# A change to a kernel

A Trainium2 kernel in Tile for eight cores. Each change is traced through the code before it is run; then its result is given, and at the end why.

## The inputs

From the reference program:

~~~python
kernel_name = 'mk_pixart_resid_d1_seqx_r8_8ba66b'
~~~

The reference program's inputs, by name, type and shape, before any split over the cores:

~~~text
x: bfloat16 [128, 64, 128]
cond_1024: bfloat16 [128, 128]
ctx_1024: bfloat16 [128, 64, 128]
L0_xcond_attn1_wq: bfloat16 [128, 1024]
L0_xcond_attn1_wk: bfloat16 [128, 1024]
L0_xcond_attn1_wv: bfloat16 [128, 1024]
L0_xcond_attn1_wo: bfloat16 [1024, 128]
L0_xcond_attn1_bo: bfloat16 [128]
L0_xcond_attn2_wq: bfloat16 [128, 1024]
L0_xcond_attn2_wk: bfloat16 [128, 1024]
L0_xcond_attn2_wv: bfloat16 [128, 1024]
L0_xcond_attn2_wo: bfloat16 [1024, 128]
L0_xcond_attn2_bo: bfloat16 [128]
L0_xcond_ff_w1: bfloat16 [128, 1024]
L0_xcond_ff_b1: bfloat16 [1024]
L0_xcond_ff_w2: bfloat16 [512, 128]
L0_xcond_ff_b2: bfloat16 [128]
L0_xcond_norm1_w: bfloat16 [128, 256]
L0_xcond_norm1_b: bfloat16 [256]
L0_xcond_norm2_w: bfloat16 [128, 256]
L0_xcond_norm2_b: bfloat16 [256]
L0_xcond_norm3_w: bfloat16 [128, 256]
L0_xcond_norm3_b: bfloat16 [256]
L0_ffn_wqkv: bfloat16 [24, 128]
L0_ffn_w1: bfloat16 [8, 704, 128]
L0_ffn_w2: bfloat16 [8, 128, 352]
~~~

## The kernel

This version passes the check below.

~~~python
import numpy as np
import concourse.bass as bass
import concourse.tile as tile
from concourse import mybir
from concourse.kernels.custom_comms import mesh
dt = mybir.dt
A = mybir.AluOpType
AF = mybir.ActivationFunctionType
AX = mybir.AxisListType
F32, F32R, F16, BF16, U32 = dt.float32, dt.float32r, dt.float16, dt.bfloat16, dt.uint32
NG, NE, NF = 4, 8, 352
EPS = 1e-5
WARM, NSTT = 7, 0
START1, START2, START3, MSTART = 3, 6, 10, 22
ZMIN, ZMAX = 1e-20, 1e30
FO = (0, 128, 224)
def input_shard_spec():
    s = (("core_a", "core_b", "hbm"), None, None)
    return {"x": s, "ctx_1024": s, "cond_1024": s[:2]}
def kernel(tc, ins, outs):
    nc = tc.nc
    out = outs[0]
    W = {k[len("L0_xcond_"):]: v for k, v in ins.items() if k.startswith("L0_xcond_")}
    x, cond, ctx = ins["x"], ins["cond_1024"], ins["ctx_1024"]
    xf = x[:, :, :].rearrange("b s d -> (b s) d")
    cf = ctx[:, :, :].rearrange("b s d -> (b s) d")
    import contextlib
    st = contextlib.ExitStack()
    with st:
        cp = st.enter_context(tc.tile_pool(name="const", bufs=1))
        gp = st.enter_context(tc.tile_pool(name="grp", bufs=2))
        sp = st.enter_context(tc.tile_pool(name="small", bufs=3))
        pp = st.enter_context(tc.tile_pool(name="ps", bufs=8, space=bass.MemoryType.PSUM))
        def psum(name="ps"):
            side = name in ("nT", "m", "bad", "z")
            return pp.tile([128, 512], F32, name=name, tag="side" if side else "ps", bufs=2 if side else 6)
        def const(shape, dtype, name):
            return cp.tile(shape, dtype, name=name)
        x0 = const([128, 8, 128], BF16, "x0")
        xr = xf.rearrange("(t p) d -> p t d", p=128)
        nc.sync.dma_start(out=x0[:, :2], in_=xr[:, :2])
        condT = const([128, 16], BF16, "condT")
        nc.scalar.dma_start_transpose(out=condT[:], in_=cond[:, :])
        def wload(name, eng, shape=None, ap=None):
            t = const(shape or [128, 1024], BF16, name)
            eng.dma_start(out=t[:], in_=ap if ap is not None else W[name][:, :])
            return t
        nw, nb, wts, rows = {}, {}, {}, {}
        def load_norm(i, eng):
            nw[i] = wload(f"norm{i}_w", eng, [128, 256])
            nb[i] = wload(f"norm{i}_b", eng, [128, 2], W[f"norm{i}_b"][:].rearrange("(h p) -> p h", p=128))
        def load_row(nm, eng):
            rows[nm] = const([128, 128], BF16, "r" + nm)
            eng.dma_start(out=rows[nm][:], in_=W[nm][:].partition_broadcast(128))
        nw[1] = wload("norm1_w", nc.sync, [128, 256])
        nb[1] = wload("norm1_b", nc.scalar, [128, 2], W["norm1_b"][:].rearrange("(h p) -> p h", p=128))
        wvr = gp.tile([128, 2, 1024], BF16, name="wvr", tag="P")
        def load_attn(i, what):
            for c in what:
                if c == "v":
                    nc.sync.dma_start(out=wvr[:, i - 1], in_=W[f"attn{i}_wv"][:, :])
                elif c == "o":
                    wts["o", i] = wload(f"attn{i}_wo", nc.sync, [128, 8, 128], W[f"attn{i}_wo"][:, :].rearrange("(hp p) d -> p hp d", p=128))
                else:
                    wts[c, i] = wload(f"attn{i}_w{c}", nc.sync)
        load_attn(1, "k")
        load_attn(1, "q")
        load_attn(1, "v")
        nc.scalar.dma_start(out=x0[:, 2:], in_=xr[:, 2:])
        ctxT = const([128, 1024], BF16, "ctxT")
        KB = [const([128, 2, 8, 2, 64, 4], BF16, "KB0")]
        VB = [const([128, 2, 2, 4, 2, 64, 4], BF16, "VB0")]
        K2B = [KB[0][:, i].bitcast(F16) for i in range(2)]
        V2B = [VB[0][:, i].bitcast(F16) for i in range(2)]
        flat = lambda t: t[:].rearrange("p a b c k d -> p (a b c k d)").bitcast(F32)
        flat7 = lambda t: t[:].rearrange("p a b c d k e -> p (a b c d k e)").bitcast(F32)
        mhalf = const([128, 4], F32, "mhalf")
        nc.gpsimd.memset(mhalf[:], -0.5)
        io = sp.tile([128, 128], dt.int32, name="io", tag="ic", bufs=2)
        nc.gpsimd.iota(io[:], pattern=[[1, 128]], base=0, channel_multiplier=-1)
        ip = const([128, 1], dt.int32, "ip")
        nc.gpsimd.iota(ip[:], pattern=[[0, 1]], base=0, channel_multiplier=1)
        ic = sp.tile([128, 128], dt.int32, name="ic", tag="ic", bufs=2)
        nc.gpsimd.iota(ic[:], pattern=[[1, 128]], base=0, channel_multiplier=0)
        nc.vector.memset(flat(KB[0])[:, :2048], 0.0)
        ident = const([128, 128], F32, "ident")
        nc.vector.tensor_scalar(ident[:], io[:], 0, None, A.is_equal)
        nc.gpsimd.memset(flat(KB[0])[:, 2048:], 0.0)
        for i in range(WARM):
            wps = psum("warm")
            nc.tensor.matmul(wps[:], lhsT=KB[0][:, 0, 0].rearrange("p a k b -> p (a k b)")[:, :128],
                             rhs=KB[0][:, 0, 0].rearrange("p a k b -> p (a k b)"), start=True, stop=True)
        emb = {}
        def make_emb(i):
            if i > 1:
                yield
            ps = psum()
            for h in range(2):
                nc.tensor.matmul(ps[:, h * 16:h * 16 + 16], lhsT=nw[i][:, h * 128:h * 128 + 128], rhs=condT[:], start=True, stop=True)
            e = const([128, 2, 16], F32, f"emb{i}")
            b1 = const([128, 2], F32, f"embb{i}")
            nc.gpsimd.tensor_copy(b1[:], nb[i][:])
            nc.gpsimd.tensor_scalar(b1[:, 0:1], b1[:, 0:1], 1.0, None, A.add)
            for h in range(2):
                nc.vector.tensor_scalar(e[:, h, :], ps[:, h * 16:h * 16 + 16], b1[:, h:h + 1], None, A.add)
            emb[i] = e
            yield
        xl = const([128, 8, 128], F32, "xl")
        def ln_stats(src, tag="mv"):
            mv = sp.tile([128, 2, 2], F32, name="mv", tag=tag, bufs=6)
            for i in range(2):
                s6 = sp.tile([128, 6], F32, name="s6", tag="s6")
                nc.vector.bn_stats(s6[:], src(i))
                nc.vector.bn_aggr(mv[:, i, :], s6[:])
            return mv
        def power(mv, mul, add, name):
            ve = sp.tile([128, 2], F32, name="ve", tag="ve")
            nc.gpsimd.tensor_scalar(ve[:], mv[:, :, 1], mul, add, A.mult, A.add)
            rs = sp.tile([128, 2], F32, name=name, tag=name)
            nc.gpsimd.tensor_tensor(rs[:], ve[:], mhalf[:, :2], A.pow)
            return rs
        def normed(i, src, mv, rs, name):
            n = sp.tile([128, 128], F32, name=name, tag="nrm", bufs=4)
            nc.vector.tensor_scalar(n[:], src, mv[:, i, 0:1], rs[:, i:i + 1], A.subtract, A.mult)
            return n
        def transpose2(tiles):
            ps = psum("nT")
            for i, n in enumerate(tiles):
                nc.tensor.transpose(ps[:, i * 128:(i + 1) * 128], n[:], ident[:])
            return ps
        def adaln(g, which, ps):
            e = emb[which]
            sc = e[:, 0, g * 4:g * 4 + 4]
            sh = e[:, 1, g * 4:g * 4 + 4]
            v = lambda ap: ap.rearrange("p (b q) -> p b q", b=4)
            t1 = sp.tile([128, 256], F32, name="t1", tag="t1", bufs=2)
            nc.vector.tensor_tensor(v(t1[:]), v(ps[:, :256]), sc[:, :, None].to_broadcast([128, 4, 64]), A.mult)
            t2 = sp.tile([128, 256], F32, name="t2", tag="t2", bufs=2)
            nc.gpsimd.tensor_tensor(v(t2[:]), v(t1[:]), sh[:, :, None].to_broadcast([128, 4, 64]), A.add)
            hT = gp.tile([128, 2, 256], BF16, name="hT", tag="hT", bufs=4)
            st8["hT", which, g] = hT
            yield
            nc.scalar.copy(hT[:, 0, :], t2[:])
            nc.gpsimd.tensor_tensor(hT[:, 1, :], t2[:], hT[:, 0, :], A.subtract)
        def split(dst_hi, dst_lo, ps):
            nc.scalar.copy(dst_hi, ps)
            nc.vector.tensor_tensor(dst_lo, ps, dst_hi, A.subtract)
        def two(ap):
            return ap.rearrange("p (c q) -> p c q", c=2)
        wvp = {}
        def permute_wv(i, eng):
            wvp[i] = const([128, 2, 2, 64, 4], BF16, f"wvp{i}")
            wr = wvr[:, i - 1].rearrange("d (b a h x) -> d h b x a", b=2, a=4, h=2)
            for h2 in range(2):
                for hb in range(2):
                    eng.tensor_copy(wvp[i][:, h2, hb], wr[:, h2, hb])
        def wv_half(i, h2):
            return wvp[i][:, h2].rearrange("d b x a -> d (b x a)")
        def kperm(ap):
            return ap.rearrange("p c k b -> p c b k")
        def stat(ap):
            return ap.rearrange("p s k -> p (s k)")
        def residual_bias(g, row, extra=None):
            r = sp.tile([128, 2, 128], F32, name="resb", tag="resb", bufs=3)
            for i in range(2):
                t = g * 2 + i
                nc.gpsimd.tensor_tensor(r[:, i, :], xl[:, t, :], rows[row][:], A.add)
                if extra is not None:
                    nc.gpsimd.tensor_tensor(r[:, i, :], r[:, i, :], extra[:, t, :], A.add)
            return r
        st8 = {}
        late = []
        def flush():
            while late:
                late.pop()()
        def ln1(g):
            t0 = g * 2
            mv = ln_stats(lambda i: x0[:, t0 + i, :])
            r2 = power(mv, 1.0 + EPS, EPS * EPS, "r2")
            yield
            ns = [normed(i, x0[:, t0 + i, :], mv, r2, "n1") for i in range(2)]
            yield
            yield from adaln(g, 1, transpose2(ns))
            st8["mv", g] = mv
        def ln1b(g):
            t0 = g * 2
            mv = st8["mv", g]
            rs = power(mv, 1.0, EPS, "rs")
            yield
            for i in range(2):
                nc.gpsimd.tensor_scalar(xl[:, t0 + i, :], x0[:, t0 + i, :], mv[:, i, 0:1], rs[:, i:i + 1], A.subtract, A.mult)
            st8["res", 1, g] = residual_bias(g, "attn1_bo")
        def lnx(which, row, extra=None):
            def f(g):
                t0 = g * 2
                mv = ln_stats(lambda i: xl[:, t0 + i, :])
                rs = power(mv, 1.0, EPS, "rs")
                yield
                ns = [normed(i, xl[:, t0 + i, :], mv, rs, "n2") for i in range(2)]
                yield
                yield from adaln(g, which, transpose2(ns))
                yield
                st8["res", which, g] = residual_bias(g, row, extra)
            return f
        def kq(which, g):
            one = which == 1
            dt_ = BF16 if one else F16
            n = 2 if one else 1
            Q = gp.tile([128, n, 8, 256], dt_, name="Q", tag="Q")
            Ks = gp.tile([128, n, 8, 64, 4], dt_, name="Ks", tag="Ks", bufs=1)
            kb, vb = (KB[0], VB[0]) if one else (K2B[g % 2], V2B[g % 2])
            st8["qkv", which, g] = (Q, kb, vb)
            for dst, w in ((Ks, wts["k", which]), (Q, wts["q", which])):
                if dst is Q or one:
                    hT = st8["hT", which, g]
                    rhs = [hT[:, 0, :], hT[:, 1, :]]
                else:
                    rhs = [ctxT[:, g * 256:g * 256 + 256]]
                for c in range(4):
                    ps = psum("qk")
                    for k in range(2):
                        hp = 2 * c + k
                        for r, x_ in enumerate(rhs):
                            nc.tensor.matmul(ps[:, k * 256:(k + 1) * 256], lhsT=w[:, hp * 128:(hp + 1) * 128], rhs=x_,
                                             start=(r == 0), stop=(r == len(rhs) - 1))
                    parts = [dst[:, hl, 2 * c:2 * c + 2] for hl in range(n)]
                    src = two(ps[:])
                    if dst is Ks:
                        parts = [kperm(p) for p in parts]
                        src = ps[:].rearrange("p (c b k) -> p c b k", c=2, b=4)
                    if one:
                        split(*parts, src)
                    else:
                        nc.scalar.copy(parts[0], src)
                    if dst is Ks and c == 3:
                        for hl in range(n):
                            for h2 in range(2):
                                pr = slice(h2 * 64, h2 * 64 + 64)
                                nc.sync.dma_start(out=kb[pr, hl, :, h2] if one else kb[pr, :, h2], in_=Ks[pr, hl])
                    yield
        def vv(which, g):
            one = which == 1
            n = 2 if one else 1
            Vs = gp.tile([128, n, 2, 2, 2, 256], BF16 if one else F16, name="Vs", tag="Vs", bufs=1)
            vb = st8["qkv", which, g][2]
            for h2 in range(2):
                for i in range(2):
                    ps = psum("v")
                    for hl in range(n):
                        l = st8["hT", 1, g][:, hl, i * 128:(i + 1) * 128] if one else ctxT[:, g * 256 + i * 128:g * 256 + i * 128 + 128]
                        nc.tensor.matmul(ps[:], lhsT=l, rhs=wv_half(which, h2), start=(hl == 0), stop=(hl == n - 1))
                    if one:
                        split(Vs[:, 0, h2, i], Vs[:, 1, h2, i], two(ps[:]))
                    else:
                        nc.vector.tensor_copy(Vs[:, 0, h2, i], two(ps[:]))
                    yield
            def place():
                for j in range(2):
                    for h2 in range(2):
                        for hl in range(n):
                            dst = vb[h2 * 64:h2 * 64 + 64, hl, j, :, h2] if one else vb[h2 * 64:h2 * 64 + 64, j, :, h2]
                            nc.sync.dma_start(out=dst.rearrange("p c x a -> p c (x a)"),
                                              in_=Vs[j * 64:j * 64 + 64, hl, h2].rearrange("p i c x -> p (i c) x"))
            late.append(place)
        fin = const([128, 1032], BF16, "fin")
        fo = lambda t: slice(t * 128 + (8 if t > 1 else 0), t * 128 + (136 if t > 1 else 128))
        onesb = const([128, 1], BF16, "onesb")
        nc.gpsimd.memset(onesb[:], 1.0)
        def score(which, g, j):
            Q, kb, vb = st8["qkv", which, g]
            s = psum("s")
            b = slice(j * 64, j * 64 + 64)
            for hp in range(8):
                o = s[:, hp * 64:(hp + 1) * 64]
                if which == 1:
                    for n, (a, c) in enumerate(((0, 0), (0, 1), (1, 0))):
                        nc.tensor.matmul(o, lhsT=stat(kb[:, a, hp, :, :, j]), rhs=Q[:, c, hp, b], start=(n == 0), stop=(n == 2))
                else:
                    nc.tensor.matmul(o, lhsT=stat(kb[:, hp, :, :, j]), rhs=Q[:, 0, hp, b], start=True, stop=True)
            return s
        def pv(which, g, j, P):
            Q, kb, vb = st8["qkv", which, g]
            o = psum("o")
            for hp in range(8):
                rhs = P[:, j, hp * 64:(hp + 1) * 64]
                dst = o[:, hp * 64:(hp + 1) * 64]
                if which == 1:
                    for hl in range(2):
                        nc.tensor.matmul(dst, lhsT=stat(vb[:, hl, j % 2, j // 2 * 2 + hp // 4, :, :, hp % 4]), rhs=rhs, start=(hl == 0), stop=(hl == 1))
                else:
                    nc.tensor.matmul(dst, lhsT=stat(vb[:, j % 2, j // 2 * 2 + hp // 4, :, :, hp % 4]), rhs=rhs, start=True, stop=True)
            return o
        zr = const([128, 8, 32], F32, "zr")
        st8["exact"] = False
        def subtract_max(s, d):
            nc.vector.tensor_copy(d, s[:])
            mb = psum("mb")
            for c in range(4):
                cs = slice(c * 128, c * 128 + 128)
                tp = psum("tp")
                nc.tensor.transpose(tp[:, :128], d[:, cs], ident[:])
                m2 = sp.tile([128, 2], F32, name="m2", tag="ve")
                nc.vector.tensor_reduce(m2[:], tp[:, :128].rearrange("p (s k) -> p s k", s=2), AX.X, A.max)
                mw = sp.tile([128, 128], F32, name="mw", tag="nrm", bufs=4)
                nc.vector.tensor_copy(mw[:].rearrange("p (s k) -> p s k", s=2), m2[:, :, None].to_broadcast([128, 2, 64]))
                nc.tensor.matmul(mb[:, cs], lhsT=mw[:], rhs=ident[:], start=True, stop=True)
            nc.vector.tensor_tensor(d, d, mb[:], A.subtract)
            return d
        def check_sums():
            z = zr[:].rearrange("p i c -> p (i c)")
            lim = sp.tile([128, 2], F32, name="lim", tag="lim", bufs=1)
            nc.vector.tensor_reduce(lim[:, 0:1], z, AX.X, A.max)
            nc.vector.tensor_reduce(lim[:, 1:2], z, AX.X, A.min)
            ok = sp.tile([128, 2], F32, name="ok", tag="ok", bufs=1)
            nc.gpsimd.tensor_scalar(ok[:, 0:1], lim[:, 0:1], ZMAX, None, A.is_le)
            nc.gpsimd.tensor_scalar(ok[:, 1:2], lim[:, 1:2], ZMIN, None, A.is_ge)
            nc.gpsimd.tensor_tensor(ok[:, 0:1], ok[:, 0:1], ok[:, 1:2], A.mult)
            nc.gpsimd.tensor_scalar(fin[:, 256:264], ok[:, 0:1].to_broadcast([128, 8]), -1.0, 1.0, A.mult, A.add)
        def any_bad():
            ps = psum("bad")
            nc.tensor.matmul(ps[:1, :64], lhsT=onesb[:], rhs=allf[0][:, :, 256:264], start=True, stop=True)
            s_ = sp.tile([1, 1], F32, name="bs", tag="bs", bufs=1)
            nc.vector.tensor_reduce(s_[:], ps[:1, :64], AX.X, A.add)
            bi = sp.tile([1, 1], dt.int32, name="bi", tag="bi", bufs=1)
            nc.vector.tensor_scalar(bi[:], s_[:], 0.0, None, A.is_gt)
            return bi
        def scores(which, g, idx):
            e = gp.tile([128, 4, 512], F32R, name="e", tag="e")
            st8["e", which, g] = e
            exact = st8["exact"]
            zps = psum("z")
            def zmm(j):
                nc.tensor.matmul(zps[:], lhsT=selz[:, j, :], rhs=e[:, j, :], start=(j == 0), stop=(j == 3))
            for j in range(4):
                s = score(which, g, j)
                src = subtract_max(s, e[:, j, :].bitcast(F32)) if exact else s[:]
                nc.scalar.activation(e[:, j, :], src, AF.Exp, scale=0.125)
                if j:
                    zmm(j - 1)
                yield
            zmm(3)
            zs = sp.tile([8, 512], F32, name="zs", tag="zs", bufs=1)
            nc.scalar.copy(zs[:], zps[:8, :])
            nc.sync.dma_start(out=zr[:, idx, :], in_=zs[:].rearrange("r (c x) -> r c x", c=16))
            yield
        def values(which, g, idx):
            e = st8["e", which, g]
            zf = sp.tile([128, 32], F32, name="zf", tag="zf", bufs=2)
            zi = sp.tile([128, 2, 32], F32R, name="zi", tag="zi", bufs=2)
            nc.vector.reciprocal(zf[:], zr[:, idx, :])
            nc.vector.tensor_copy(zi[:, 0], zf[:])
            nc.vector.tensor_tensor(zi[:, 1], zf[:], zi[:, 0].bitcast(F32), A.subtract)
            r = rz[idx % 2]
            for h in range(2):
                nc.sync.dma_start(out=r[h * 8:h * 8 + 8, :].bitcast(F32).rearrange("r (c x) -> r c x", c=16), in_=zi[:, h].bitcast(F32))
            yield
            P = gp.tile([128, 4, 512], F16, name="P", tag="P")
            OT = gp.tile([128, 2, 8, 256], BF16, name="OT", tag="OT")
            def norm(j):
                rb = psum("rb")
                nc.tensor.matmul(rb[:], lhsT=selb[:, j, :], rhs=r[:], start=True, stop=True)
                nc.vector.tensor_tensor(P[:, j, :], e[:, j, :].bitcast(F32), rb[:], A.mult)
            def value(j):
                o = pv(which, g, j, P)
                ov = o[:].rearrange("p (h q) -> p h q", h=8)
                split(OT[:, 0, :, j * 64:j * 64 + 64], OT[:, 1, :, j * 64:j * 64 + 64], ov)
            def proj(i):
                ps = psum("y")
                w = wts["o", which]
                for hp in range(8):
                    for hl in range(2):
                        nc.tensor.matmul(ps[:, :128], lhsT=OT[:, hl, hp, i * 128:(i + 1) * 128], rhs=w[:, hp, :],
                                         start=(hp == 0 and hl == 0), stop=(hp == 7 and hl == 1))
                nc.vector.tensor_tensor(xl[:, g * 2 + i, :], ps[:, :128], st8["res", which, g][:, i, :], A.add)
            norm(0)
            norm(1)
            yield
            value(0)
            norm(2)
            yield
            value(1)
            norm(3)
            yield
            value(2)
            proj(0)
            yield
            value(3)
            yield
            proj(1)
        def ffn(g):
            t0 = g * 2
            hT, res = st8["hT", 3, g], st8["res", 3, g]
            Fh = gp.tile([128, 2, 4, 256], BF16, name="Fh", tag="P")
            ups, gls, fs = {}, {}, {}
            for s_ in range(6):
                c = s_
                if c < 4:
                    ps = ups[c] = psum("u")
                    for k in (1, 0):
                        for hl in range(2):
                            nc.tensor.matmul(ps[:, k * 256:(k + 1) * 256], lhsT=wts["ff1"][:, (k * 4 + c) * 128:(k * 4 + c + 1) * 128], rhs=hT[:, hl, :],
                                             start=(hl == 0), stop=(hl == 1))
                    gls[c] = sp.tile([128, 256], F32, name="gl", tag="gl", bufs=2)
                    nc.scalar.activation(gls[c][:], ps[:, 256:], AF.Gelu, bias=wts["fb"][:, 4 + c:5 + c])
                c = s_ - 2
                if 0 <= c < 4:
                    nc.scalar.copy(Fh[:, 0, c, :], fs[c][:])
                    (nc.gpsimd if c % 2 else nc.vector).tensor_tensor(Fh[:, 1, c, :], fs[c][:], Fh[:, 0, c, :], A.subtract)
                c = s_ - 1
                if 0 <= c < 4:
                    fs[c] = sp.tile([128, 256], F32, name="f32", tag="f32", bufs=2)
                    nc.vector.scalar_tensor_tensor(fs[c][:], ups[c][:, :256], wts["fb"][:, c:c + 1], gls[c][:], A.add, A.mult)
                yield
            for i in range(2):
                ps = psum("y")
                for c in range(4):
                    for hl in range(2):
                        nc.tensor.matmul(ps[:, :128], lhsT=Fh[:, hl, c, i * 128:(i + 1) * 128], rhs=wts["ff2"][:, c, :],
                                         start=(c == 0 and hl == 0), stop=(c == 3 and hl == 1))
                nc.vector.tensor_tensor(xl[:, t0 + i, :], ps[:, :128], res[:, i, :], A.add)
                yield
        hN = const([128, 2, 1024], BF16, "hN")
        sw = const([128, 8, 8], F16, "sw")
        def gate(g):
            t0 = g * 2
            mv = ln_stats(lambda i: xl[:, t0 + i, :])
            rs = power(mv, 1.0, EPS, "rs")
            yield
            ns = [normed(i, xl[:, t0 + i, :], mv, rs, "n4") for i in range(2)]
            gs = slice(g * 256, g * 256 + 256)
            yield
            ps = transpose2(ns)
            split(hN[:, 0, gs], hN[:, 1, gs], ps[:, :256])
            yield
            mp = psum("m")
            for i in range(2):
                for hl in range(2):
                    nc.tensor.matmul(mp[:, i * 32:i * 32 + 32], lhsT=hN[:, hl, g * 256 + i * 128:g * 256 + i * 128 + 128], rhs=wts["wg"][:],
                                     start=(hl == 0), stop=(hl == 1))
            yield
            m = sp.tile([128, 2, 32], F32, name="m", tag="m", bufs=2)
            nc.vector.tensor_copy(m[:], mp[:, :64].rearrange("p (i c) -> p i c", i=2))
            B4 = [128, 2, 8, 8]
            t4 = lambda nm: sp.tile(B4, F32, name=nm, tag="g" + nm, bufs=1)
            pr, tn, dn = t4("pr"), t4("tn"), t4("dn")
            nc.gpsimd.tensor_tensor(pr[:], m[:, :, 0:8][:, :, :, None].to_broadcast(B4), m[:, :, 8:16][:, :, None, :].to_broadcast(B4), A.mult)
            mx = sp.tile([128, 2, 8], F32, name="mx", tag="mx", bufs=2)
            nc.vector.tensor_reduce(mx[:], pr[:], AX.X, A.max)
            nc.gpsimd.tensor_tensor(pr[:], pr[:], mx[:, :, :, None].to_broadcast(B4), A.subtract)
            yield
            nc.scalar.activation(tn[:], pr[:], AF.Tanh, scale=0.5)
            nc.gpsimd.tensor_scalar(dn[:], tn[:], -1.0, 1.0, A.mult, A.add)
            yield
            nc.vector.reciprocal(dn[:], dn[:])
            nc.vector.scalar_tensor_tensor(tn[:], tn[:], 1.0, dn[:], A.add, A.mult)
            nc.gpsimd.tensor_tensor(dn[:], tn[:], m[:, :, 24:32][:, :, None, :].to_broadcast(B4), A.mult)
            yield
            zz = sp.tile([128, 2, 16], F32, name="zz", tag="zz", bufs=2)
            nc.vector.tensor_reduce(zz[:, :, :8], tn[:], AX.X, A.add)
            nc.vector.tensor_reduce(zz[:, :, 8:], dn[:], AX.X, A.add)
            nc.vector.reciprocal(zz[:, :, :8], zz[:, :, :8])
            lg = sp.tile([128, 2, 8], F32, name="lg", tag="lg", bufs=2)
            nc.vector.tensor_tensor(lg[:], zz[:, :, :8], zz[:, :, 8:], A.mult)
            m8 = sp.tile([128, 2, 8], F32, name="m8", tag="m8", bufs=2)
            i8 = sp.tile([128, 2, 8], U32, name="i8", tag="i8", bufs=2)
            for i in range(2):
                nc.vector.max(m8[:, i], lg[:, i])
                nc.vector.max_index(i8[:, i], m8[:, i], lg[:, i])
            yield
            i8f = sp.tile([128, 2, 2], F32, name="i8f", tag="i8f", bufs=2)
            nc.gpsimd.tensor_copy(i8f[:], i8[:, :, :2])
            sc = sp.tile([128, 2, 2], F32, name="sc", tag="sc", bufs=2)
            nc.gpsimd.tensor_tensor(sc[:, :, 0], m8[:, :, 0], m8[:, :, 1], A.subtract)
            nc.scalar.activation(sc[:, :, 1], sc[:, :, 0], AF.Tanh, scale=0.5)
            nc.gpsimd.tensor_scalar(sc[:, :, 0], sc[:, :, 1], 0.5, 0.5, A.mult, A.add)
            nc.gpsimd.tensor_scalar(sc[:, :, 1], sc[:, :, 1], -0.5, 0.5, A.mult, A.add)
            yield
            s1 = sp.tile([128, 2, 2, 8], F32, name="s1", tag="s1", bufs=2)
            for i in range(2):
                for k in range(2):
                    nc.gpsimd.tensor_scalar(s1[:, i, k, :], icf[:, :8], i8f[:, i, k:k + 1], sc[:, i, k:k + 1], A.is_equal, A.mult)
            nc.gpsimd.tensor_tensor(sw[:, t0:t0 + 2, :], s1[:, :, 0, :], s1[:, :, 1, :], A.add)
            yield
            st8["sw", g] = True
            if g < NSTT:
                return
            hs = gp.tile([128, 8, 256], BF16, name="hs", tag=("Q", "Q", "OT", "OT")[g])
            for e in range(0, NE, 2):
                ps = psum("sb")
                for k in range(2):
                    for i in range(2):
                        nc.tensor.matmul(ps[:, k * 256 + i * 128:k * 256 + i * 128 + 128],
                                         lhsT=sw[:, t0 + i, e + k:e + k + 1].to_broadcast([128, 128]), rhs=identb[:], start=True, stop=True)
                if e == 0:
                    yield
                sb = sp.tile([128, 512], F16, name="sb", tag="sb", bufs=2)
                nc.scalar.copy(sb[:], ps[:])
                nc.vector.tensor_tensor(hs[:, e:e + 2, :], two(sb[:]), hN[:, 0, gs][:, None, :].to_broadcast([128, 2, 256]), A.mult)
                yield
            st8["hs", g] = hs
        def moe(g):
            gs = slice(g * 256, g * 256 + 256)
            scaled = g >= NSTT
            py = [psum("ye") for i in range(2)] if scaled else None
            def down(e, Hs):
                pp_ = py or [psum("ye")] * 2
                for i in range(2):
                    t = g * 2 + i
                    dst = pp_[i][:, :128] if scaled else pp_[i][:, i * 128:(i + 1) * 128]
                    for c in range(3):
                        nc.tensor.matmul(dst, lhsT=Hs[:, c, i * 128:(i + 1) * 128], rhs=wts["w2"][:, c, e * 128:(e + 1) * 128],
                                         start=((e == 0 or not scaled) and c == 0), stop=((e == NE - 1 or not scaled) and c == 2))
                    if not scaled:
                        o = fin[:, fo(t)] if e == NE - 1 else xl[:, t, :]
                        nc.vector.scalar_tensor_tensor(o, dst, sw[:, t, e:e + 1], xl[:, t, :], A.mult, A.add)
            queue = []
            for e in range(NE):
                Hs = gp.tile([128, 3, 256], BF16, name="Hs", tag="Hs", bufs=6)
                for c in range(3):
                    ps = psum("ag")
                    for half, x_ in ((0, hN[:, 0, gs]), (1, st8["hs", g][:, e, :] if scaled else hN[:, 0, gs])):
                        o = e * 704 + half * 352 + FO[c]
                        nc.tensor.matmul(ps[:, half * 256:(half + 1) * 256], lhsT=wts["w1"][:, o:o + 128], rhs=x_, start=True, stop=True)
                    sa = sp.tile([128, 256], BF16, name="sa", tag="sa")
                    nc.scalar.activation(sa[:], ps[:, :256], AF.Silu)
                    nc.vector.tensor_tensor(Hs[:, c, :], ps[:, 256:], sa[:], A.mult)
                if st8.get(("sw", g)):
                    while queue:
                        down(*queue.pop(0))
                queue.append((e, Hs))
                assert len(queue) < 6
                yield
            while queue:
                down(*queue.pop(0))
            if scaled:
                for i in range(2):
                    t = g * 2 + i
                    nc.vector.tensor_tensor(fin[:, fo(t)], py[i][:, :128], xl[:, t, :], A.add)
            yield
        of = out[:, :, :].rearrange("b s d -> (b s) d").rearrange("(r t p) d -> p r t d", r=8, t=8, p=128)
        kf = KB[0][:].rearrange("p a b c k d -> p (a b c k d)")
        vf = VB[0][:].rearrange("p a b c d k e -> p (a b c d k e)")
        allf = {g: (vf if g else kf)[:, o:o + 8 * n].rearrange("p (r f) -> p r f", r=8)
                for g, o, n in ((0, 0, 264), (1, 0, 256), (2, 2048, 256), (3, 4096, 256))}
        def send(g):
            a = allf[g]
            mesh.tile_mesh_allgather_device(tc, a, fin[:, g * 256 + 8 * (g > 0):g * 256 + 264], "R p f -> S p R f",
                                            replica_groups=[list(range(8))])
            for i in range(2):
                eng = nc.sync if i else nc.scalar
                eng.dma_start(out=of[:, :, 2 * g + i], in_=a[:, :, i * 128:(i + 1) * 128])
        def run(gen, n=10 ** 6):
            for _ in range(n):
                if next(gen, "end") == "end":
                    return
        def sel(part, icf=None):
            if part == 0:
                ipf = const([128, 1], F32, "ipf")
                nc.vector.tensor_copy(ipf[:], ip[:])
                icf = const([128, 128], F32, "icf")
                nc.vector.tensor_copy(icf[:], ic[:])
                ph = const([128, 1], F32, "ph")
                nc.vector.tensor_scalar(ph[:], ipf[:], 64.0, None, A.is_ge)
                for j in range(4):
                    pj = const([128, 1], F32, f"pj{j}")
                    nc.vector.tensor_scalar(pj[:], ph[:], float(2 * j), None, A.add)
                    nc.vector.tensor_scalar(selz[:, j, :], icf[:], pj[:, 0:1], None, A.is_equal)
                st8["ipf"] = ipf
                return icf
            i7 = sp.tile([128, 1], dt.int32, name="i7", tag="i7", bufs=1)
            nc.vector.tensor_scalar(i7[:], ip[:], 7, None, A.bitwise_and)
            ip7 = st8["ip7"] = const([128, 1], F32, "ip7")
            nc.vector.tensor_copy(ip7[:], i7[:])
            ch = sp.tile([128, 128], F32, name="ch", tag="ch", bufs=1)
            nc.gpsimd.tensor_scalar(ch[:], icf[:], 64.0, None, A.is_ge)
            for j in range(4):
                cj = sp.tile([128, 128], F32, name=f"cj{j}", tag="cj", bufs=1)
                nc.gpsimd.tensor_scalar(cj[:], ch[:], float(2 * j), None, A.add)
                nc.gpsimd.tensor_scalar(selb[:, j, :], cj[:], st8["ip7"][:, 0:1], None, A.is_equal)
            for i in range(2):
                t = const([128, 512], F32R, f"rz{i}")
                nc.gpsimd.tensor_scalar(t[:].rearrange("p (a b) -> p a b", a=4), icf[:, None, :].to_broadcast([128, 4, 128]), 0.0, None, A.mult)
                rz.append(t)
        selz = const([128, 4, 128], F32R, "selz")
        selb = const([128, 4, 128], F32R, "selb")
        identb = const([128, 128], F16, "identb")
        rz = []
        man = contextlib.ExitStack()
        man.enter_context(tc.manual_schedule())
        l0, l1 = ln1(0), ln1(1)
        vbz = flat7(VB[0])
        zero_vb = lambda q: nc.gpsimd.memset(vbz[:, q * 1024:(q + 1) * 1024], 0.0)
        run(l0, 1)
        run(make_emb(1))
        zero_vb(0)
        run(l0, 2)
        run(l1, 1)
        icf = sel(0)
        run(l0)
        k0 = kq(1, 0)
        run(k0, 1)
        run(l1, 1)
        run(k0, 1)
        permute_wv(1, nc.gpsimd)
        run(k0, 2)
        run(l1, 1)
        load_row("attn1_bo", nc.sync)
        load_attn(1, "o")
        run(k0, 1)
        run(l1)
        run(k0)
        for q in range(1, 4):
            zero_vb(q)
        sel(1, icf)
        nc.gpsimd.tensor_copy(identb[:], ident[:])
        def loads(i):
            if i == 0:
                nc.sync.dma_start_transpose(out=ctxT[:], in_=cf)
                load_norm(2, nc.sync)
                load_row("attn2_bo", nc.sync)
                for c in "kvqo":
                    load_attn(2, c)
            elif i == 1:
                load_norm(3, nc.sync)
                load_row("ff_b2", nc.sync)
                wts["ff1"] = wload("ff_w1", nc.sync)
                ffb1 = wload("ff_b1", nc.sync, [128, 8], W["ff_b1"][:].rearrange("(c p) -> p c", p=128))
                wts["ff2"] = wload("ff_w2", nc.sync, [128, 4, 128], W["ff_w2"][:, :].rearrange("(c p) d -> p c d", p=128))
                wts["fbr"] = ffb1
            elif i == 2:
                wg = wts["wg"] = const([128, 32], BF16, "wg")
                for r in (0, 8):
                    nc.sync.dma_start_transpose(out=wg[:, 2 * r:2 * r + 16], in_=ins["L0_ffn_wqkv"][r:r + 16, :])
                wts["w1"] = const([128, NE * 704], BF16, "w1T")
                wts["w2"] = const([128, 3, NE * 128], BF16, "w2T")
            w1f = ins["L0_ffn_w1"][:, :, :].rearrange("e f d -> (e f) d")
            w2f = ins["L0_ffn_w2"][:, :, :].rearrange("e d f -> (e d) f")
            if i in (2, 3, 4, 5):
                q = i - 2
                nc.sync.dma_start_transpose(out=wts["w1"][:, q * 1408:(q + 1) * 1408], in_=w1f[q * 1408:(q + 1) * 1408, :])
            if i in (3, 4, 5):
                c = i - 3
                nc.sync.dma_start_transpose(out=wts["w2"][:, c, :], in_=w2f[:, FO[c]:FO[c] + 128])
            if i == 6:
                nc.gpsimd.memset(wts["w2"][:32, 2, :], 0.0)
        jobs = [(1, g) for g in range(4)] + [(2, g) for g in range(4)]
        lns = [ln1] * 4 + [lnx(2, "attn2_bo")] * 4 + [lnx(3, "ff_b2", x0)] * 4
        nil = lambda: iter(())
        old = nil()
        for i in range(8):
            S = scores(*jobs[i], i)
            V = vv(*jobs[i])
            K = kq(*jobs[i + 1]) if i < 7 else nil()
            L = lns[i + 2]((i + 2) % 4)
            if i == 1:
                run(make_emb(2))
                permute_wv(2, nc.gpsimd)
            if i == 2:
                run(make_emb(3))
                wts["fb"] = const([128, 8], F32, "fb")
                nc.gpsimd.tensor_copy(wts["fb"][:], wts["fbr"][:])
            run(S, 1)
            run(L, 1)
            run(K, 1)
            run(S, 1)
            run(K, 1)
            run(S, 1)
            run(L, 1)
            run(K, 1)
            run(S, 2)
            run(K, 1)
            loads(i)
            if i == 7:
                break
            run(old, 1)
            run(V, 1)
            run(L, 1)
            for _ in range(4):
                run(old, 1)
                run(K, 1)
                run(V, 1)
                run(L, 1)
            if i < 4:
                run(ln1b(i))
            new = values(*jobs[i], i)
            run(new, 1)
            run(old)
            run(K)
            run(V)
            run(L)
            flush()
            old = new
        def tail(g):
            if g >= 2:
                yield from lns[8 + g](g)
            yield from ffn(g)
            yield from gate(g)
        def experts():
            for g in range(4):
                yield from moe(g)
                send(g)
        new = values(*jobs[7], 7)
        man.close()
        T = [tail(g) for g in range(4)]
        gens = [[0, old], [0, V], [0, L], [0, T[0]], [3, new], [START1, T[1]], [START2, T[2]], [START3, T[3]]]
        tick = 0
        E = iter(range(4))
        mo, mg = None, -1
        flushed = False
        while gens or mg < 4:
            for it in list(gens):
                if tick >= it[0] and next(it[1], "end") == "end":
                    gens.remove(it)
                    if it[1] is V:
                        flush()
            if mo is None and tick >= MSTART and (mg + 1 < NSTT or ("hs", mg + 1) in st8):
                mg += 1
                if mg == 4:
                    break
                mo = moe(mg)
            if mo is not None and next(mo, "end") == "end":
                send(mg)
                mo = None
                if mg == 0:
                    bi = any_bad()
                if mg == 3:
                    mg = 4
            if tick == MSTART:
                check_sums()
            tick += 1
        flag = nc.values_load(bi[:1, :1], min_val=0, max_val=1)
        with tc.If(flag > 0):
            st8.clear()
            st8["exact"] = True
            nc.gpsimd.memset(flat(KB[0]), 0.0)
            nc.gpsimd.memset(flat7(VB[0]), 0.0)
            for i, (which, g) in enumerate(jobs):
                run(lns[i](g))
                if which == 1:
                    run(ln1b(g))
                run(kq(which, g))
                run(scores(which, g, i))
                run(vv(which, g))
                flush()
                run(values(which, g, i))
            for g in range(4):
                run(lns[8 + g](g))
                run(ffn(g))
                run(gate(g))
                run(moe(g))
                send(g)
~~~

## The check

Each version is built for the chip and then run in the instruction-level simulator with its race detector on. The run must end, and the outputs must be finite and agree with the reference within bounds. A version can fail by a data race, a semaphore race, a deadlock, NaN or inf, wrong values, a read of memory that it has not written, or a refusal by the build. The simulator fills memory that was never written with NaN and refuses most reads of bytes that still belong to an earlier tile. Tile gives a tile its slot at its first write; tiles of one tag take their slots in the order in which the code first writes them, while other ready work may be reordered; a deadlock over slots is found when the kernel is built.

## Change 1, to the kernel above

~~~diff
--- before.py
+++ after.py
@@ -31,9 +31,12 @@
         gp = st.enter_context(tc.tile_pool(name="grp", bufs=2))
         sp = st.enter_context(tc.tile_pool(name="small", bufs=3))
         pp = st.enter_context(tc.tile_pool(name="ps", bufs=8, space=bass.MemoryType.PSUM))
+        BANKS = {'moe': 3, 'ye': 1, 'side': 2, 'ps': 2}
+        KIND = {"s": "moe", "ag": "moe", "z": "ye", "ye": "ye", "bad": "ye", "nT": "side", "m": "side", "sb": "side"}
         def psum(name="ps"):
-            side = name in ("nT", "m", "bad", "z")
-            return pp.tile([128, 512], F32, name=name, tag="side" if side else "ps", bufs=2 if side else 6)
+            k = KIND.get(name, "ps")
+            k = k if k in BANKS else "ps"
+            return pp.tile([128, 512], F32, name=name, tag=k, bufs=BANKS[k])
         def const(shape, dtype, name):
             return cp.tile(shape, dtype, name=name)
         x0 = const([128, 8, 128], BF16, "x0")
@@ -501,15 +504,15 @@
         def moe(g):
             gs = slice(g * 256, g * 256 + 256)
             scaled = g >= NSTT
-            py = [psum("ye") for i in range(2)] if scaled else None
+            py = [psum("ye")] * 2 if scaled else None
             def down(e, Hs):
                 pp_ = py or [psum("ye")] * 2
                 for i in range(2):
                     t = g * 2 + i
-                    dst = pp_[i][:, :128] if scaled else pp_[i][:, i * 128:(i + 1) * 128]
+                    dst = pp_[i][:, i * 128:(i + 1) * 128]
                     for c in range(3):
                         nc.tensor.matmul(dst, lhsT=Hs[:, c, i * 128:(i + 1) * 128], rhs=wts["w2"][:, c, e * 128:(e + 1) * 128],
-                                         start=((e == 0 or not scaled) and c == 0), stop=((e == NE - 1 or not scaled) and c == 2))
+                                         start=(e == 0 and i == 0 and c == 0), stop=(e == NE - 1 and i == 1 and c == 2))
                     if not scaled:
                         o = fin[:, fo(t)] if e == NE - 1 else xl[:, t, :]
                         nc.vector.scalar_tensor_tensor(o, dst, sw[:, t, e:e + 1], xl[:, t, :], A.mult, A.add)
@@ -535,7 +538,7 @@
             if scaled:
                 for i in range(2):
                     t = g * 2 + i
-                    nc.vector.tensor_tensor(fin[:, fo(t)], py[i][:, :128], xl[:, t, :], A.add)
+                    nc.vector.tensor_tensor(fin[:, fo(t)], py[i][:, i * 128:(i + 1) * 128], xl[:, t, :], A.add)
             yield
         of = out[:, :, :].rearrange("b s d -> (b s) d").rearrange("(r t p) d -> p r t d", r=8, t=8, p=128)
         kf = KB[0][:].rearrange("p a b c k d -> p (a b c k d)")
~~~

### Trace

1. The diff, hunk by hunk.
 - Hunk 1 splits the PSUM pool by name. "moe" has 3 slots (names s, ag), "ye" has 1 (z, ye, bad), "side" has 2 (nT, m, sb). "ps" has 2 and holds every other name: warm, ps, qk, v, o, rb, y, u, mb, tp.
 - Hunk 2 gives both halves of `py` one tile. `dst` is always `[:, i*128:(i+1)*128]`, with one start (e 0, i 0, c 0) and one stop (e 7, i 1, c 2).
 - Hunk 3 makes the closing add read columns `i * 128:(i + 1) * 128`.

2. Space. 3 + 1 + 2 + 2 = 8 tiles of 512 fp32, 2 KiB per partition each. The PSUM page gives 8 banks, so the pool fits exactly.

3. Does a manual-schedule stretch hold more tiles of a tag than there are slots?
 - kq: `ps = psum("qk")`, two or four matmuls, then split or copy with no yield between. At most 1 is held.
 - vv, value, norm and proj have the same form: written and read inside one step.
 - `adaln(g, 1, transpose2(ns))` reads nT into t1 before its first yield, so 0 side tiles are held across steps.
 - z is first written by `zmm(0)` at j = 1, held over the interleaved K and L steps, and read by `nc.scalar.copy(zs[:], zps[:8, :])` in the fifth step of S. The loop runs S 1+1+1+2 = 5 steps, so z of job i is released before z of job i+1. One slot suffices, and `bad` and `ye` come only after job 7.
 - s is read by the Exp in the step that writes it. 3 slots are ample.

4. ffn after `man.close()`, tag "ps" with 2. At s_ = 0 u0 is written and the Gelu reads half of it. At s_ = 1 u1 is written while u0 is held (2 live), then `scalar_tensor_tensor` frees u0. At s_ = 3 u3 joins u2, and u2 goes. T[0] has s_ = 3 at tick 3 and T[1] writes its u0 in the same tick: u3 and u0' are held. At tick 4 T[0] writes no u and frees u3, then T[1] writes u1'. Other generators in those ticks (old, V, new) write and read one tile at a time. new at tick 3 uses no PSUM in its first step, and at tick 4 it stands after T[0] in the list, so u3 is free. Its two rb tiles can each use the slot beside u0'. Over the u and rb tiles the count never passes 2 there.

5. Even with a third u waiting, would there be a cycle? The held u is freed by the Gelu and the `scalar_tensor_tensor`, which need gl and f32 slots. Those are freed by reads that need no newer u. No ring forms.

6. Tag "side" with sb added. gate holds mp across one yield, and sb for e = 0 across one yield. Counting ticks: T[0] gate starts at about 8, mp 11, sb e = 0 at 18, then 2, 4, 6 at 20, 21, 22. T[1] runs three later: sb e = 0 at 21. T[2] runs lnx first, so its gate starts at about 18 and mp falls at 21. At tick 22 T[0] writes sb e = 6 while T[1] sb e = 0 and T[2] mp are both held.

7. Can that third write ever get a slot? T[1]'s tile is freed by `nc.scalar.copy(sb[:], ps[:])`, whose SBUF tile of tag "sb" is first written after T[0]'s e = 6 copy. That one waits behind T[0] and could close a ring alone. T[2]'s mp is freed by `nc.vector.tensor_copy(m[:], ...)`. This copy needs an m slot of 2, and m of gate 0 was last read by the dn product near tick 14. That copy is ready independently, frees a side slot and T[0] proceeds. A deadlock would need two e = 0 tiles of other gates held together. They stand at 18, 21, 28 and 32, each for one tick, so that never occurs. This is the tightest count in the change.

8. Tag "ye" at the moe joins. moe(0) holds it from `down(0, ...)` to the two adds into fin. Then send(0), then `any_bad` writes `ps[:1, :64]`, which waits for the gather into `allf[0]`. moe(1) first writes ye only after the `tensor_reduce` of bad. Its ag work fills at most 6 Hs and then waits. The gather needs fin from moe(0) and check_sums from tick 22, nothing from moe(1), on any core. It costs time but makes no cycle.

9. The shared bank: written-bits. e = 0, i = 0, c = 0 has start and writes columns 0-127 on 128 partitions. By the Trainium skill's PSUM page, first_mm clears the bits of the whole bank on those quadrants. i = 0, c = 1, 2 add. i = 1, c = 0 has no start: columns 128-255 have clear bits, so it overwrites. c = 1, 2 add. e = 3: all add. e = 7 adds, with stop on the last. No second start wipes i = 0. This is the page's first idiom, with disjoint columns.

10. Could an i = 1 matmul run before the start matmul? Both need Hs c = 0 of expert 0 and the same w2 slice, and the slot is obtained by the tile's first write, which the code issues as i = 0, c = 0. The tensor engine page has MATMULs start and complete in program order. Nothing makes the later one ready earlier.

11. Bank collision: DVE adds the i = 0 columns while PE could still write i = 1? All `down` calls precede the adds, and the accesses are to one tile and bank, which the framework orders between engines by bank. Previously the halves had separate banks, and now the order covers both. ScalarE does not touch it.

12. Stale state in the bank: bad clears only quadrant 0, but moe(1)'s start covers all four quadrants. z likewise begins with its own start over 128 partitions.

13. Hunk 3: `py[i][:, i*128:(i+1)*128]` matches dst. One PSUM operand, xl in SBUF, output bf16 fin: legal for VectorE.

14. Exact branch. First-write order in "ps" is tp0, mb, tp1, tp2, tp3, with mb held to the final subtract. Slots come from a free pool, so tp1 takes tp0's after the reduce, tp2 takes tp1's, and so on. 2 suffice. The next j's tp0 takes the free slot and its mb waits for the subtract, which needs nothing later. z has its own bank, s has moe's.

15. Weighing. No certain fault was found. The riskiest new access is the unstarted i = 1 matmul on columns 128-255, closed by `start=(e == 0 and i == 0 and c == 0)` clearing the whole bank first. The second risk is the side count at tick 22, closed by the independent copy into m. The forecast is a pass, with slot deadlock as the main remaining doubt.

Verdict before the run: it passes the check (chance of passing: 80 in 100).

### Result

The version deadlocked.

~~~text
concourse.bass_interp.DeadlockException: Deadlock detected!
Tile Fh_2702 (needed by I-2787, InstTensorCopy from kernel.py::410) is waiting for a slot of tag 'P' of pool 'grp' (bufs=2); all of that tag's slots are held by Fh_2583, P_2729.
Tile resb_2965 (needed by I-2966, InstTensorTensor from kernel.py::170) is waiting for a slot of tag 'resb' (without tag= or offset=, a tile's tag is its name) of pool 'small' (bufs=3); all of that tag's slots are held by resb_2169, resb_2409, resb_2636.
Tile f32_2824 (needed by I-2825, InstTensorScalarPtr from kernel.py::415) is waiting for a slot of tag 'f32' (without tag= or offset=, a tile's tag is its name) of pool 'small' (bufs=2); all of that tag's slots are held by f32_2744, f32_2789.
Tile y_2837 (needed by I-2838, InstMatmult from kernel.py::421) is waiting for a slot of tag 'ps' of pool 'ps' (bufs=2); all of that tag's slots are held by u_2780, u_2815.
If the tiles on a line above must be live at the same time, raise bufs= for their tag or give some of them another tag.
Core 0, ins I-2788, InstTensorTensor from kernel.py::411 deadlocked waiting for instruction I-2787, InstTensorCopy from kernel.py::410 to complete in instruction I-2788
Core 0, ins I-2823, InstTensorTensor from kernel.py::411 deadlocked waiting for instruction I-2822, InstTensorCopy from kernel.py::410 to complete in instruction I-2823
Core 0, ins I-2839, InstMatmult from kernel.py::421 deadlocked waiting for instruction I-2838, InstMatmult from kernel.py::421 to start in instruction I-2839
Core 0, ins I-2840, InstMatmult from kernel.py::421 deadlocked waiting for instruction I-2839, InstMatmult from kernel.py::421 to start in instruction I-2840
Core 0, ins I-2846, InstTensorTensor from kernel.py::423 deadlocked waiting for instruction I-2845, InstMa
~~~

## Trying a fix

The message, cut at its end, shows a slot ring. In the 'ps' line, y_2837 waits behind u_2780 and u_2815. By ticks these are T[0]'s second y (tick 7) and T[1]'s u for c = 2 and 3 (ticks 5, 6). f32_2824 must free the first u, but f32_2744 and f32_2789 hold both f32 slots until T[1]'s Fh_2702 is written. Fh_2702 waits in tag 'P' for Fh_2583, which y_2837's matmuls must release, or for P_2729, whose remaining o tiles come after that y. `'ps': 2` with u left in it closes the ring; six slots had left room. A repair can keep blocked u tiles off the banks of y, o and rb. "moe" has three slots, its s is finished and ag starts after the last u.

~~~diff
--- before.py
+++ after.py
@@ -33,5 +33,5 @@
         pp = st.enter_context(tc.tile_pool(name="ps", bufs=8, space=bass.MemoryType.PSUM))
         BANKS = {'moe': 3, 'ye': 1, 'side': 2, 'ps': 2}
-        KIND = {"s": "moe", "ag": "moe", "z": "ye", "ye": "ye", "bad": "ye", "nT": "side", "m": "side", "sb": "side"}
+        KIND = {"s": "moe", "ag": "moe", "u": "moe", "z": "ye", "ye": "ye", "bad": "ye", "nT": "side", "m": "side", "sb": "side"}
         def psum(name="ps"):
             k = KIND.get(name, "ps")
~~~

T[0]'s second y then meets only rb, o and y tiles, which drain without Fh_2702. It frees Fh_2583, then Fh, f32 and u follow. The pool stays at 8 banks. T[3] writes its last u at tick 17 and the first ag comes at tick 23, so "moe" is not contested. The remaining risk is the side tag at tick 22, hidden until now: T[2]'s copy into m should free a slot there. A pass is likely. Chance of passing: 84 in 100.

The patched version was refused by the build.

~~~text
[INTERNAL_ERROR] [NCC_INLA001] Unhandled exception with message: === BIR verification failed ===
Reason: Instruction output is consumed by FP32r matmult I-4586 but is not rounded to FP32r
Instruction: I-4497
Opcode: TensorCopy
Instruction Source: (TensorCopy: I-4497)Source Kernel "test_kernel:timed_kernel"File "kernel.py",line 299
~~~

### A second try, on top of the first

The slot deadlock is no longer reported: the build now stops later, at a fault that it had hidden, though the simulated result is still unseen. Line 299 is `nc.vector.tensor_copy(d, s[:])` in `subtract_max`. There d is `e[:, j, :].bitcast(F32)`, so copy and subtract put plain F32 into bytes of an F32R tile. Counting tiles and instructions, I-4586 lies 89 after I-4497, which fits `zmm(0)` of a which-1 job in the exact arm. Exp rewrites those bytes, yet the verifier links the copy to the matmul. The kernel before the change passed with these lines, so the new bank split likely altered the emitted order. A repair can keep unrounded writes out of e. A separate d in tag "zs" does so: that slot already spans 512 F32, so no space is added.

~~~diff
--- before.py
+++ after.py
@@ -337,5 +337,5 @@
             for j in range(4):
                 s = score(which, g, j)
-                src = subtract_max(s, e[:, j, :].bitcast(F32)) if exact else s[:]
+                src = subtract_max(s, sp.tile([128, 512], F32, name="dmx", tag="zs", bufs=1)[:]) if exact else s[:]
                 nc.scalar.activation(e[:, j, :], src, AF.Exp, scale=0.125)
                 if j:
~~~

In scores the only writer of e is then Exp, whose output is F32R, so neither the copy nor the subtract can feed an FP32r matmul. The one "zs" slot passes from d to the next d after Exp reads it, and to zs after the fourth, without a ring. SBUF size is unchanged. The remaining risks are a further verifier complaint about another F32 view, such as the DMA into rz, and a simulated result not yet seen. Chance of passing: 77 in 100.

The patched version passed the check.

The run confirms that the two patches together pass, though not on a chip. The first cures the slot ring and keeps the four-tag split; neither was tested alone to a pass. The second removes F32 writes from `e`. In program order Exp rewrote those bytes before any FP32r matmul read them, so by the printed lines this patch only quiets the verifier. Its single "zs" slot gives up overlap between one `d` and the next. The altered emitted order was a guess that no run tested.

## Why change 1 failed

The rule is that a slot is given at a tile's first write and returned only after its last use. A tile whose reader must first write into another tag therefore stays held for as long as that other tag is full. The check states when a slot is given, and the "held by" lines of the message show that it is kept until the last use. Before the change the "ps" tag had 6 slots, so a y tile had room beside two blocked u tiles, and the wait for an `Fh` slot ended by itself.

The second fault has its own rule, as the message puts it: here the build refuses an FP32r matmul that consumes a TensorCopy's output not rounded to FP32r. It comes from the verifier's message. The lines of `subtract_max` stood in the kernel before the change and passed there. The printed lines do not show what protected them. In program order Exp writes the same columns of `e` as F32R before the matmul reads them, so there the message reports no wrong value by itself.

On a chip. The build stops while the instructions are being ordered, so no program exists and nothing reaches a chip.

The trace in hindsight. Step 5 went wrong. It says gl and f32 slots "are freed by reads that need no newer u. No ring forms." The f32 tile is freed by the copy and subtract into `Fh`, and that copy needs a slot of tag "P". No step visited `Fh = gp.tile([128, 2, 4, 256], BF16, name="Fh", tag="P")`, which shares two slots with `P` of `values`.

Step 4 followed the u tiles through ticks 3 and 4 and stopped, one tick before `T[1]` first writes `Fh`. Its assumption that each u is freed one step after it is written fails from tick 5 on. All of this is printed.

Step 7 called the side count the tightest, and step 15 ranked it among the risks; the ring lay in tag "ps" instead. The message names no side tile, and the patched version keeps two side slots and passes. Step 14 counted the slots of the exact branch but not the dtype through which `subtract_max` writes `e`. The refusal could hardly be forecast from the printed lines, since the same lines had passed before the change.

To carry over. When a change cuts the slots of a PSUM tag shared by interleaved generators, follow each held tile's freeing instruction through every tag in which it must first write a tile, then through what must run to free that tag's holders, back into PSUM where it leads there, and continue until every holder has finished, counting slots from first writes and not from `tile()` calls.
